# A change to a kernel

A Trainium2 kernel in raw Bass. Each change is traced through the code before it is run; then its result is given, and at the end why.

## The inputs

From the reference program:

~~~python
kernel_name = 'mk_prb_d2_jaxref_r4_9a1ab1'
~~~

The reference program's inputs, by name, type and shape:

~~~text
L0_attn_x: float32 [4, 1024, 256]
L0_attn_Wq: float32 [256, 256]
L0_attn_Wk: float32 [256, 256]
L0_attn_Wv: float32 [256, 256]
L0_ffn_Wr: float32 [256, 8]
L0_ffn_br: float32 [8]
L0_ffn_W1: float32 [8, 256, 1024]
L0_ffn_b1: float32 [8, 1024]
L0_ffn_W2: float32 [8, 1024, 256]
L0_ffn_b2: float32 [8, 256]
L1_attn_W_qkv: float32 [256, 768]
L1_attn_W_out: float32 [256, 256]
L1_ffn_W_r: float32 [256, 256]
L1_ffn_W_k: float32 [256, 256]
L1_ffn_W_v: float32 [256, 256]
L1_ffn_mu_r: float32 [256]
L1_ffn_mu_k: float32 [256]
~~~

## The kernel

This version passes the check below. Parts that the changes do not touch are left out, as marked.

~~~python
from contextlib import ExitStack
import concourse.bass as bass
from concourse import mybir
F32 = mybir.dt.float32
F32R = mybir.dt.float32r
BF16 = mybir.dt.bfloat16
I32 = mybir.dt.int32
U32 = mybir.dt.uint32
ALU = mybir.AluOpType
ACT = mybir.ActivationFunctionType
X = mybir.AxisListType.X
ds = bass.ds
P = 128
# ... lines 14 to 20 left out
        self.B, self.T, self.D = x.shape
        self.E, _, self.H = W1.shape
        self.N = self.B * self.T
        self.DC = self.D // P
        self.HC = self.H // P
        self.BT = self.T // P
# ... lines 27 to 31 left out
def constants(nc, s):
    ctx = s.ctx
    def sb(name, shape, dt=F32):
        return ctx.enter_context(nc.sbuf_tensor(name, shape, dt))
# ... lines 36 to 51 left out
    s.rows_loaded = [ctx.enter_context(nc.semaphore(f"rows_loaded{u}")) for u in range(2)]
    s.later_loaded = ctx.enter_context(nc.semaphore("later_loaded"))
    s.gathered = [ctx.enter_context(nc.semaphore(f"gathered{u}")) for u in range(s.BT)]
    s.raw_loaded = [ctx.enter_context(nc.semaphore(f"raw_loaded{n}")) for n in range(2)]
    s.projecting = [ctx.enter_context(nc.semaphore(n)) for n in (
        "xh_ready", "xl_ready", "proj_mm", "proj_hi", "proj_lo")]
    s.attending = [ctx.enter_context(nc.semaphore(n)) for n in (
        "score_mm", "max_done", "prob_ready", "prob_turned", "pT_hi", "pT_lo", "pv_mm", "inv_done", "attended")]
    s.ps = ctx.enter_context(nc.psum_tensor("ps", [P, 8, 512], F32))
# ... lines 61 to 75 left out
def norm_route_attend(nc, s, x, Wq, Wk, Wv, Wr, br, b1, W1, W2, xn_rows, dispatched):
    B, BT, NT, D, DC, E, K, T, M, MT = s.B, s.BT, s.NT, s.D, s.DC, s.E, s.K, s.T, s.M, s.MT
    ps = s.ps
    with ExitStack() as ctx:
        def sb(name, shape, dt=F32):
            return ctx.enter_context(nc.sbuf_tensor(name, shape, dt))
        def sem(name):
            return ctx.enter_context(nc.semaphore(name))
# ... lines 84 to 116 left out
        x_loaded = [sem(f"x_loaded{n}") for n in range(len(UNITS))]
        w_loaded, small_loaded = sem("w_loaded"), sem("small_loaded")
        const_ready, zero_ready, zero_filled = sem("const_ready"), sem("zero_ready"), sem("zero_filled")
        padded = sem("padded")
        wh_ready, wl_ready = sem("wh_ready"), sem("wl_ready")
        w_turned, wqkT_ready, folded, ah_ready, al_ready = (sem(n) for n in (
            "w_turned", "wqkT_ready", "folded", "ah_ready", "al_ready"))
        b1_turned, b1_ready = sem("b1_turned"), sem("b1_ready")
        stats_done, mv_done, std_done, rstd_done, xn_ready = (sem(n) for n in (
            "stats_done", "mv_done", "std_done", "rstd_done", "xn_ready"))
        xn_stored = [sem(f"xn_stored{u}") for u in range(2)]
        turned, xnT_ready, lgT_mm, lgT_ready, lg_turned, lg_ready = (sem(n) for n in (
            "turned", "xnT_ready", "lgT_mm", "lgT_ready", "lg_turned", "lg_ready"))
        step = sem("step")
        centered, exp_done, picked, counted, routed = (sem(n) for n in (
            "centered", "exp_done", "picked", "counted", "routed"))
        row_loaded = [sem(f"row_loaded{u}") for u in range(4)]
        scattered = [sem(f"scattered{u}") for u in range(4)]
        xh_ready, xl_ready, proj_mm, proj_hi, proj_lo = s.projecting
        score_mm, max_done, prob_ready, prob_turned, pT_hi, pT_lo, pv_mm, inv_done, attended = s.attending
# ... lines 137 to 145 left out
        NPROJ = NZ + BT // 2
# ... lines 147 to 188 left out
        def _(pool):
# ... lines 190 to 192 left out
            pool.memset(s.ident[:, :], 0.0).then_inc(const_ready, 1)
            pool.memset(ident_b[:, :], 0.0).then_inc(const_ready, 1)
            pool.memset(above[:, :], 0.0).then_inc(const_ready, 1)
            pool.memset(earlier[:, :], 1.0).then_inc(const_ready, 1)
            pool.memset(ones[:, :], 1.0).then_inc(const_ready, 1)
            pool.memset(s.eps[:, :], EPS).then_inc(const_ready, 1)
            pool.iota(tile_no[:, :], [[1, MT + 1]], base=0, channel_multiplier=0,
                      allow_small_or_imprecise_dtypes=True).then_inc(const_ready, 1)
            pool.iota(rank8[:, :], [[-1, E]], base=E, channel_multiplier=0,
                      allow_small_or_imprecise_dtypes=True).then_inc(const_ready, 1)
            pool.wait_ge(const_ready, 8)
            for m in (s.ident, ident_b):
                pool.affine_select(out=m[:, :], in_=m[:, :], compare_op=ALU.not_equal, fill=1.0, base=0,
                                   pattern=[[-1, P]], channel_multiplier=1).then_inc(const_ready, 1)
            pool.affine_select(out=above[:, :], in_=above[:, :], compare_op=ALU.is_ge, fill=MASKED, base=0,
                               pattern=[[-1, P]], channel_multiplier=1).then_inc(const_ready, 1)
            pool.affine_select(out=earlier[:, :], in_=earlier[:, :], compare_op=ALU.is_gt, fill=0.0, base=0,
                               pattern=[[1, P]], channel_multiplier=-1).then_inc(const_ready, 1)
# ... lines 211 to 224 left out
        def _(pe):
            pe.wait_ge(const_ready, 12)
# ... lines 227 to 312 left out
            def attend(b, first, last):
# ... lines 314 to 336 left out
                def values(a):
# ... lines 338 to 341 left out
                    pe.wait_ge(attended, BT * b + a + 1)
# ... lines 343 to 347 left out
                for a in range(BT):
# ... lines 349 to 356 left out
                    if a == 0:
                        pe.wait_ge(attended, BT * b + 2)
# ... lines 359 to 369 left out
        def _(act):
            act.wait_ge(const_ready, 12)
# ... lines 372 to 376 left out
            def turned_out(b):
                for q in range(4):
                    act.wait_ge(turned, 4 * b + q + 1)
                    at = slice(q // 2 * 512, (q // 2 + 1) * 512)
                    act.activation(xnT(b, q % 2, at), ps[:, q, :], ACT.Copy).then_inc(xnT_ready, 1)
# ... lines 382 to 395 left out
            act.activation(s.b1T[:, :], ps[:, 7, 0:E * s.HC], ACT.Copy).then_inc(b1_ready, 1)
# ... lines 397 to 401 left out
            act.activation(wh[:, :, :], w3[:, 2], ACT.Copy).then_inc(wh_ready, 1)
# ... lines 403 to 408 left out
            act.activation(xh[:, 0], xnT_early[:, :, 0:T], ACT.Copy).then_inc(xh_ready, 1)
# ... lines 410 to 433 left out
            def attend(b, first, last):
# ... lines 435 to 441 left out
                def turned_hi(a):
                    act.wait_ge(prob_turned, BT * b + a + 1)
                    act.wait_ge(attended, BT * b + a + 1)
                    L = (ORDER[a] + 1) * P
                    act.activation(pTh[:, a % 2, 0:ORDER[a] + 1, :].rearrange("p j q -> p (j q)"),
                                   ps[:, 4:6, :].rearrange("p h k -> p (h k)")[:, 0:L], ACT.Copy).then_inc(pT_hi, 1)
# ... lines 448 to 461 left out
        def _(dve):
            V = nc.vector
            dve.sem_inc(attended, 2)
            dve.wait_ge(const_ready, 12)
# ... lines 466 to 492 left out
            for n in range(2, len(UNITS)):
                if n + 1 < len(UNITS):
                    statistics(n + 1)
                if n == len(UNITS) - 1:
# ... lines 497 to 500 left out
                    V.scalar_tensor_tensor(al[:, :, :], ps[:, 7, :].rearrange("p (c d) -> p c d", c=DC), D ** -0.5,
                                           ah[:, :, :].bitcast(F32), ALU.mult, ALU.subtract).then_inc(al_ready, 1)
# ... lines 503 to 512 left out
            def project_lo(b, results):
                for n in results:
# ... lines 515 to 519 left out
                    else:
                        at = (slice(None), slice(2 * (n - NZ), 2 * (n - NZ) + 2), slice(None))
                        V.tensor_tensor(vl[at], ps[:, bank_of(n), :].rearrange("p (j d) -> p j d", j=2),
                                        vh[at].bitcast(F32), ALU.subtract).then_inc(proj_lo, 1)
# ... lines 524 to 529 left out
            V.tensor_tensor(R[0], lg, per_tile(col[:, 0, :]), ALU.subtract).then_inc(centered, 1)
# ... lines 531 to 585 left out
            def attend(b, first, last):
# ... lines 587 to 592 left out
                def turned_lo(a):
                    dve.wait_ge(pT_hi, BT * b + a + 1)
                    n = ORDER[a] + 1
                    V.tensor_tensor(pTl[:, a % 2, 0:n, :].rearrange("p j q -> p (j q)"),
                                    ps[:, 4:6, :].rearrange("p h k -> p (h k)")[:, 0:n * P],
                                    pTh[:, a % 2, 0:n, :].rearrange("p j q -> p (j q)").bitcast(F32),
                                    ALU.subtract).then_inc(pT_lo, 1)
                def add_attention(a):
# ... lines 601 to 604 left out
                    V.scalar_tensor_tensor(x_tile(b * BT + i), ps[:, 6 + a % 2, 0:D], row_inv[:, i:i + 1],
                                           x_tile(b * BT + i), ALU.mult, ALU.add).then_inc(attended, 1)
# ... lines 607 to 637 left out
def experts(nc, s, W1, W2, b2, W_qkv, W_r, W_k, W_v, dispatched, expert_out):
    D, DC, E, H, HC, M, MT = s.D, s.DC, s.E, s.H, s.HC, s.M, s.MT
    MS = M // P
    NQ = HC // 2
    ps = s.ps
    with ExitStack() as ctx:
        def sb(name, shape, dt=F32):
            return ctx.enter_context(nc.sbuf_tensor(name, shape, dt))
        def sem(name):
            return ctx.enter_context(nc.semaphore(name))
# ... lines 648 to 658 left out
        b2_loaded, passed = sem("b2_loaded"), sem("passed")
        rows_loaded = s.rows_loaded
        w1_loaded = [s.raw_loaded[0], sem("w1_loaded_odd")]
        w2_loaded = [s.raw_loaded[1], sem("w2_loaded_odd")]
        y_stored = [sem(f"y_stored{u}") for u in range(2)]
        last_stored = sem("last_stored")
        w1_hi, w1_lo, w2_hi, w2_lo = sem("w1_hi"), sem("w1_lo"), sem("w2_hi"), sem("w2_lo")
        rows_turned, xT_hi, xT_lo = sem("rows_turned"), sem("xT_hi"), sem("xT_lo")
        up_mm, relu_done, h_hi, h_lo, down_mm, y_done = (sem(n) for n in (
# ... lines 668 to 679 left out
        def first(g):
# ... lines 681 to 765 left out
        def _(act):
            def split(g, u, q):
                cols = slice(q * H // NQ, (q + 1) * H // NQ)
                act.activation(w1h[:, u, :, cols], w1raw[u][:, :, cols], ACT.Copy).then_inc(w1_hi, 1)
# ... lines 770 to 778 left out
            def body(g, u):
# ... lines 780 to 782 left out
                for q in range(NQ):
# ... lines 784 to 789 left out
                    act.activation(hh[:, 2 * q:2 * q + 2, :], h32[:, 2 * q:2 * q + 2, :], ACT.Copy).then_inc(h_hi, 1)
# ... lines 791 to 800 left out
        def _(dve):
            V = nc.vector
            def split1(g, u, q):
                dve.wait_ge(w1_hi, NQ * (2 * g + u) + q + 1)
                cols = slice(q * H // NQ, (q + 1) * H // NQ)
                V.tensor_tensor(w1l[:, u, :, cols], w1raw[u][:, :, cols], w1h[:, u, :, cols].bitcast(F32),
                                ALU.subtract).then_inc(w1_lo, 1)
# ... lines 808 to 815 left out
            def turned_lo(g, u):
                dve.wait_ge(xT_hi, 2 * g + u + 1)
                V.tensor_tensor(xTl[:, :, :], ps[:, 6, :].rearrange("p (c m) -> p c m", c=DC),
                                xTh[:, :, :].bitcast(F32), ALU.subtract).then_inc(xT_lo, 1)
# ... lines 820 to 825 left out
            def body(g, u):
# ... lines 827 to 829 left out
                for q in range(NQ):
                    dve.wait_ge(h_hi, NQ * j + q + 1)
                    at = (slice(None), slice(2 * q, 2 * q + 2), slice(None))
                    V.tensor_tensor(hl[at], h32[at], hh[at].bitcast(F32), ALU.subtract).then_inc(h_lo, 1)
# ... lines 834 to 844 left out
                if first(g):
# ... lines 846 to 852 left out
def combine_and_layer1(nc, s, expert_out, W_out, mu_r, mu_k, rope_cos, rope_sin, out):
    B, BT, D, DC, T, K = s.B, s.BT, s.D, s.DC, s.T, s.K
    HD = rope_cos.shape[1]
    HP = P // HD
    NG = BT // 2
    LOADS = 1 + 2 * DC + 2
    HB = T // 2
    ps = s.ps
    with ExitStack() as ctx:
        def sb(name, shape, dt=F32):
            return ctx.enter_context(nc.sbuf_tensor(name, shape, dt))
        def sem(name):
            return ctx.enter_context(nc.semaphore(name))
# ... lines 866 to 869 left out
        xnT = sb("xnT1", [P, DC, T + 1])
        qk = sb("qk", [P, 2, 2, 2 * D])
        with ExitStack() as attention_only:
            def parts(name, shape):
                return [attention_only.enter_context(nc.sbuf_tensor(name + half, shape, F32R)) for half in "hl"]
            zh, zl = parts("z_last_", [P, DC, T])
# ... lines 876 to 885 stand in the diff
        rot, straight = (s.shared[:, n, :].rearrange("p (u j d) -> p u j d", u=2, j=2) for n in range(2))
        v1 = sb("v1", [P, BT, DC, P + 1])
        qT = xkT
        kv = sb("kv", [P, DC, P + HP])
        same_head, head_of = sb("same_head", [P, P]), sb("head_of", [P, HP])
        wout = sb("wout", [P, DC, D])
        wqkvh, wqkvl = sb("wqkvh", [P, DC, 3 * D], F32R), sb("wqkvl", [P, DC, 3 * D], F32R)
# ... lines 893 to 898 stand in the diff
        loaded, const_ready, weights_turned, weights_ready, passed = (sem(n) for n in (
            "loaded", "const_ready1", "weights_turned", "weights_ready", "passed1"))
        first_added, combined = sem("first_added"), sem("combined")
# ... lines 902 to 907 stand in the diff
        k_mm, k_out, squared, r_mm, gate_ready = (sem(n) for n in ("k_mm", "k_out", "squared", "r_mm", "gate_ready"))
        qT_mm, qT_ready, kv_mm, kv_ready, v_mm, gated = (sem(n) for n in (
            "qT_mm", "qT_ready", "kv_mm", "kv_ready", "v_mm", "gated"))
        nd_mm, den_clipped, den_inv, att_ready, att_turned, oT_ready = (sem(n) for n in (
            "nd_mm", "den_clipped", "den_inv", "att_ready", "att_turned", "oT_ready"))
        wh_ready, wl_ready, xh_ready, xl_ready = (sem(n) for n in ("wh_ready1", "wl_ready1", "xh_ready1", "xl_ready1"))
        out_mm, out_added, final, stored = (sem(n) for n in ("out_mm", "out_added", "final", "stored"))
        gate_added, last_final = sem("gate_added"), sem("last_final")
        kh_ready, kl_ready, proj_mm, proj_hi, proj_lo = s.projecting
        score_mm, max_done, prob_ready, prob_turned, pT_hi, pT_lo, pv_mm, inv_done, attended = s.attending
# ... lines 918 to 928 left out
        def turns(b, u):
            i, size, count = units(b)[u]
            banks = (1, 3) if isinstance(b, int) and b == 0 else (2 * u, 2 * u + 1)
            return [(c, banks[c], slice(0, size * P), slice(i * P, (i + size) * P), 2 * (count - 1) + c + 1)
# ... lines 933 to 935 left out
        LAST = B - 1
        ORDER = (7, 6, 5, 4, 3, 2, 1, 0)
        NZ = DC * (T // 512)
        NPROJ = NZ + BT // 2
        PROJECTED, ATTENDED = NPROJ * LAST, BT * LAST
# ... lines 941 to 950 left out
        block = ctx.enter_context(nc.Block())
        @block.sync
        def _(sp):
            sp.dma_start(wout[:, :, :], W_out.rearrange("(c p) e -> p c e", p=P)).then_inc(loaded, 16)
# ... lines 955 to 961 left out
            for b in range(B - 1):
                sp.wait_ge(final, NG * b + NG)
# ... lines 964 to 971 left out
        def _(pool):
            def gather_beside(b):
                beside = [(qkv_mm, NG * b + n + 1) for n in range(NG)]
                beside += [(k_mm, 4 * b + 1), (k_mm, 4 * b + 3), (r_mm, NG * b + 1), (r_mm, NG * b + 3)]
                for start, size, count in units(b):
                    pool.wait_ge(combined, count)
                    for i in range(start, start + size):
                        product, count = beside[i]
                        pool.wait_ge(product, count)
                        gather(pool, s, expert_out, b + 1, i)
            gather(pool, s, expert_out, 0, 0)
            pool.memset(same_head[:, :], 1.0).then_inc(const_ready, 1)
            pool.memset(xnT[:, :, 0:1], 0.0).then_inc(const_ready, 1)
            pool.memset(v1[:, :, :, P:P + 1], 1.0).then_inc(const_ready, 1)
            heads = same_head[:, :].rearrange("p (h f) -> p h f", f=HD)
            pool.wait_ge(const_ready, 3)
            pool.affine_select(out=heads, in_=heads, compare_op=ALU.is_ge, fill=0.0, base=0,
                               pattern=[[-HD, HP], [0, HD]], channel_multiplier=1).then_inc(const_ready, 1)
            pool.wait_ge(const_ready, 4)
            pool.affine_select(out=heads, in_=heads, compare_op=ALU.is_gt, fill=0.0, base=HD,
                               pattern=[[HD, HP], [0, HD]], channel_multiplier=-1).then_inc(const_ready, 1)
            pool.wait_ge(const_ready, 5)
            pool.tensor_copy(head_of[:, :], heads[:, :, 0]).then_inc(const_ready, 1)
            for i in range(1, BT):
                gather(pool, s, expert_out, 0, i)
            def finish(b):
                for n in range(NG):
                    if b == B - 1:
                        pool.wait_ge(gated, NG * b + n + 1)
                        pool.tensor_tensor(x_tile(b * BT + 2 * n, 2), x_tile(b * BT + 2 * n, 2),
                                           gate[:, 2 * n:2 * n + 2, :].rearrange("p j d -> p (j d)"), ALU.add
# ... lines 1003 to 1005 left out
                    pool.tensor_tensor(x_tile(b * BT + 2 * n, 2), x_tile(b * BT + 2 * n, 2),
                                       gate[:, 2 * n:2 * n + 2, :].rearrange("p j d -> p (j d)"), ALU.add
                                       ).then_inc(final, 1)
# ... lines 1009 to 1014 left out
        def _(pe):
# ... lines 1016 to 1030 left out
            def product(dst, lhsT, rhs):
                pe.matmul(dst, lhsT(0), rhs(0), start=True, stop=False)
                return pe.matmul(dst, lhsT(1), rhs(1), start=False, stop=True)
            def product_of_parts(dst, ah, al, bh, bl):
                for c in range(DC):
                    pe.matmul(dst, ah(c), bh(c), start=(c == 0), stop=False)
                    pe.matmul(dst, ah(c), bl(c), start=False, stop=False)
                    mm = pe.matmul(dst, al(c), bh(c), start=False, stop=(c == DC - 1))
                return mm
            def tile_of(i):
                return slice(i * P, (i + 1) * P)
            def half_of(h):
                return slice(h * HB, (h + 1) * HB)
# ... lines 1044 to 1047 left out
            def project(results):
                for n in results:
# ... lines 1050 to 1052 left out
                    if n < NZ:
                        m, half = n // 2, n % 2
                        pe.wait_ge(kl_ready, LAST + half + 1)
                        at = slice(half * 512, (half + 1) * 512)
                        for c in range(DC):
                            mm = three(bank, ah[:, c, tile_of(m)], al[:, c, tile_of(m)], kh[:, c, at], kl[:, c, at],
# ... lines 1059 to 1066 left out
            def scores(a):
# ... lines 1068 to 1071 left out
                for h in range((L + 511) // 512):
                    w = min(512, L - 512 * h)
                    bank, ks = ps[:, 2 * (a % 2) + h, 0:w], slice(512 * h, 512 * h + w)
                    for c in range(DC):
                        three(bank, zh[:, c, tile_of(i)], zl[:, c, tile_of(i)], kh[:, c, ks], kl[:, c, ks],
# ... lines 1077 to 1079 left out
            def turn_rows(a):
                pe.wait_ge(prob_ready, ATTENDED + a + 1)
                if a == 0:
                    pe.wait_ge(weights_ready, 1)
                if a > 0:
                    pe.wait_ge(pT_lo, ATTENDED + a)
                for j in range(ORDER[a] + 1):
                    mm = pe.transpose(ps[:, 4 + j // 4, (j % 4) * P:(j % 4 + 1) * P], prob[:, a % 2, tile_of(j)],
                                      s.ident[:, :])
                mm.then_inc(prob_turned, 1)
            def values(a):
                i = ORDER[a]
                pe.wait_ge(pT_lo, ATTENDED + a + 1)
                if a == 0:
                    pe.wait_ge(proj_lo, PROJECTED + NPROJ)
                pe.wait_ge(attended, ATTENDED + a + 1)
# ... lines 1096 to 1099 left out
            def attend_last():
                project(range(NPROJ - 1))
                scores(0)
                for a in range(BT):
# ... lines 1104 to 1106 left out
                    if a == 0:
                        pe.wait_ge(attended, ATTENDED + 2)
# ... lines 1109 to 1118 left out
            def body(b, first, last):
                pe.wait_ge(out_added, NG * b + NG - 1)
                for n in range(NG):
                    if first and n < 2:
                        pe.wait_ge(attended, ATTENDED + BT + 2)
# ... lines 1124 to 1129 left out
                    for j in range(2):
                        i = 2 * n + j
                        ah, al = (lambda c: xh[:, c, tile_of(i)]), (lambda c: xl[:, c, tile_of(i)])
                        product_of_parts(ps[:, (4 + 3 * n + j) % 8, :], ah, al,
                                         lambda c: wqkvh[:, c, 0:2 * D], lambda c: wqkvl[:, c, 0:2 * D])
# ... lines 1135 to 1148 stand in the diff
                    for j in range(2):
                        mm = product(ps[:, 4 + n, j * D:(j + 1) * D], lambda c: xrT[:, c, tile_of(2 * n + j)],
                                     lambda c: wT[:, 0, c, :])
                    mm.then_inc(r_mm, 1)
                for n in range(4):
# ... lines 1154 to 1157 left out
                    for i in range(4):
                        mm = pe.transpose(ps[:, n, tile_of(i)], feat[:, 4 * h + i, tile_of(c)], s.ident[:, :])
                    mm.then_inc(qT_mm, 1)
                pe.wait_ge(gate_ready, NG * b + 2)
                for c in range(DC):
                    for i in range(BT):
                        mm = pe.matmul(ps[:, 4 + c, 0:P + 1], feat[:, i, D + c * P:D + (c + 1) * P], v1[:, i, c, :],
                                       start=(i == 0), stop=(i == BT - 1))
                mm.then_inc(kv_mm, 1)
                def mix_values(pairs):
                    for n in pairs:
                        if n == 2:
                            pe.wait_ge(qT_ready, 4 * b + 2)
                        for j in range(2):
                            mm = product(ps[:, (6 + n) % 8, j * D:(j + 1) * D],
                                         lambda c: act_k[:, c, tile_of(2 * n + j)], lambda c: wT[:, 2, c, :])
                        mm.then_inc(v_mm, 1)
                def quotients(pairs):
                    for n in pairs:
                        if n >= 2:
                            pe.wait_ge(gated, NG * b + 2 * (n - 1))
                        for i in (2 * n, 2 * n + 1):
                            for c in range(DC):
                                mm = pe.matmul(ps[:, (2 + i) % 8, c * (P + HP):(c + 1) * (P + HP)],
                                               qT[:, c, tile_of(i)], kv[:, c, :], start=True, stop=True)
                        mm.then_inc(nd_mm, 1)
# ... lines 1184 to 1200 stand in the diff
                mix_values(range(3))
                pe.wait_ge(qT_ready, 4 * b + 4)
                pe.wait_ge(kv_ready, b + 1)
# ... lines 1204 to 1219 left out
        def _(act):
            def deviation(b, u):
                i, size, count = units(b)[u]
                act.wait_ge(mv_done, count)
                at = slice(i, i + size)
# ... lines 1225 to 1232 left out
            def turned_out(b, u):
                for c, bank, cols, tokens, count in turns(b, u):
                    act.wait_ge(turned, count)
                    at = slice(1 + tokens.start, 1 + tokens.stop)
# ... lines 1237 to 1245 stand in the diff
            def project_hi(results):
                for n in results:
                    act.wait_ge(proj_mm, PROJECTED + n + 1)
                    if n < NZ:
                        act.activation(z_half(zh, n), ps[:, bank_of(n), :], ACT.Copy).then_inc(proj_hi, 1)
                    else:
                        act.activation(v_pair(vh, n), pair_of_tiles(ps[:, bank_of(n), :]), ACT.Copy
                                       ).then_inc(proj_hi, 1)
            def softmax(a):
                i = ORDER[a]
                act.wait_ge(max_done, ATTENDED + a + 1)
                act.activation(prob[:, a % 2, 0:(i + 1) * P], score_columns(a), ACT.Exp, bias=neg_max[:, i:i + 1],
                               accum_out=row_sum[:, i:i + 1]).then_inc(prob_ready, 1)
            def turned_hi(a):
                act.wait_ge(prob_turned, ATTENDED + a + 1)
                act.wait_ge(attended, ATTENDED + a + 1)
                act.activation(pTh[:, a % 2, 0:ORDER[a] + 1, :].rearrange("p j q -> p (j q)"), turned_columns(a), ACT.Copy
                               ).then_inc(pT_hi, 1)
            for half in range(2):
                at = slice(half * 512, (half + 1) * 512)
                act.activation(kh[:, :, at], s.xnT_last[:, :, at], ACT.Copy).then_inc(kh_ready, 1)
            act.wait_ge(weights_turned, 1)
            act.activation(wT[:, :, :, :].rearrange("p n c d -> p n (c d)"), ps[:, 4:7, :], ACT.Copy
                           ).then_inc(weights_ready, 1)
            project_hi(range(NPROJ - 1))
            softmax(0)
            for a in range(BT):
# ... lines 1273 to 1275 left out
                if a == 0:
                    project_hi([NPROJ - 1])
                    act.wait_ge(s.later_loaded, 16 * 4)
                    act.activation(wqkvh[:, :, :], s.wqkv, ACT.Copy).then_inc(wh_ready, 1)
                if a == 2:
                    deviation(0, 0)
                if a == 3:
                    normalized(0, 0)
                    deviation(0, 1)
                if a == 4:
                    normalized(0, 1)
                if a == 5:
                    act.wait_ge(const_ready, 3)
                    turned_out(0, 0)
# ... lines 1290 to 1295 stand in the diff
                    act.wait_ge(summed, NG * b + n + 1 + 2)
                    act.activation(two, straight[:, n % 2], ACT.Relu, scale=-1.0).then_inc(clipped, 1)
                    act.wait_ge(clipped, NG * b + n + 1)
# ... lines 1299 to 1305 stand in the diff
                    for j in range(2):
                        bank = ps[:, (4 + 3 * n + j) % 8, :]
                        act.activation(qk[:, n % 2, j, 0:D], bank[:, 0:D], ACT.Copy, scale=HD ** -0.5)
                        act.activation(qk[:, n % 2, j, D:2 * D], bank[:, D:2 * D], ACT.Copy)
                    act.activation(v1[:, 2 * n:2 * n + 2, :, 0:P],
                                   ps[:, (6 + 3 * n) % 8, :].rearrange("p (j c f) -> p j c f", j=2, c=DC), ACT.Copy
# ... lines 1312 to 1317 stand in the diff
                    at = act_k[:, m, h * HB:(h + 1) * HB]
                    act.activation(at, ps[:, n, :], ACT.Relu).then_inc(k_out, 1)
                def square(n):
                    act.wait_ge(k_out, 4 * b + n + 1)
                    m, h = n // 2, n % 2
                    at = act_k[:, m, h * HB:(h + 1) * HB]
                    act.activation(at, at, ACT.Square).then_inc(squared, 1)
                relu(0)
# ... lines 1326 to 1333 stand in the diff
                                   ).then_inc(gate_ready, 1)
                for n in range(4):
                    square(n)
                for n in range(4):
                    act.wait_ge(qT_mm, 4 * b + n + 1)
                    h, c = n // 2, n % 2
                    act.activation(qT[:, c, h * HB:(h + 1) * HB], ps[:, n, :], ACT.Copy).then_inc(qT_ready, 1)
                if not last:
                    for u in range(2):
                        deviation(b + 1, u)
                        normalized(b + 1, u)
# ... lines 1345 to 1351 stand in the diff
                    turned_out(b + 1, 1)
            sequences(act, body)
        @block.vector
        def _(dve):
# ... lines 1356 to 1358 left out
            def turned_lo(b, u):
                for c, _, _, tokens, count in turns(b, u):
                    dve.wait_ge(xh_ready, count)
                    V.tensor_tensor(xl[:, c, tokens], xnT[:, c, 1 + tokens.start:1 + tokens.stop],
                                    xh[:, c, tokens].bitcast(F32), ALU.subtract).then_inc(xl_ready, 1)
# ... lines 1364 to 1384 left out
            def scales(b, u):
                i, size, count = units(b)[u]
                at = slice(i, i + size)
# ... lines 1388 to 1392 left out
            def project_lo(results):
                for n in results:
                    dve.wait_ge(proj_hi, PROJECTED + n + 1)
                    if n < NZ:
                        V.tensor_tensor(z_half(zl, n), ps[:, bank_of(n), :], z_half(zh, n).bitcast(F32), ALU.subtract
                                        ).then_inc(proj_lo, 1)
                    else:
                        V.tensor_tensor(v_pair(vl, n), pair_of_tiles(ps[:, bank_of(n), :]), v_pair(vh, n).bitcast(F32),
                                        ALU.subtract).then_inc(proj_lo, 1)
            def row_max(a):
                i = ORDER[a]
                dve.wait_ge(score_mm, ATTENDED + a + 1)
                V.tensor_reduce(neg_max[:, i:i + 1], score_columns(a), X, ALU.max, negate=True).then_inc(max_done, 1)
            def rows_lo(a):
                dve.wait_ge(pT_hi, ATTENDED + a + 1)
                n = ORDER[a] + 1
                V.tensor_tensor(pTl[:, a % 2, 0:n, :].rearrange("p j q -> p (j q)"), turned_columns(a),
                                pTh[:, a % 2, 0:n, :].rearrange("p j q -> p (j q)").bitcast(F32), ALU.subtract
                                ).then_inc(pT_lo, 1)
            def add_attention(a):
                i = ORDER[a]
                V.reciprocal(row_inv[:, i:i + 1], row_sum[:, i:i + 1]).then_inc(inv_done, 1)
                dve.wait_ge(inv_done, ATTENDED + a + 1)
                dve.wait_ge(pv_mm, ATTENDED + a + 1)
                V.scalar_tensor_tensor(x_tile(LAST * BT + i), ps[:, 6 + a % 2, 0:D], row_inv[:, i:i + 1],
                                       x_tile(LAST * BT + i), ALU.mult, ALU.add).then_inc(attended, 1)
# ... lines 1419 to 1425 left out
            for a in range(BT):
# ... lines 1427 to 1429 left out
                if a == 0:
                    project_lo([NPROJ - 1])
                    dve.wait_ge(wh_ready, 1)
                    V.tensor_tensor(wqkvl[:, :, :], s.wqkv, wqkvh[:, :, :].bitcast(F32), ALU.subtract
# ... lines 1434 to 1448 left out
            def body(b, first, last):
                def mix(dst, m, scaled, done):
                    dve.wait_ge(scaled, b + 1)
                    for c in range(DC):
                        op = V.scalar_tensor_tensor(dst[:, c, :], xnT[:, c, 0:T], rest_of_mu[:, m, c:c + 1],
                                                    dst[:, c, :], ALU.mult, ALU.add)
                    op.then_inc(done, 1)
                def turn_by_position(n):
# ... lines 1457 to 1466 left out
                    for half in range(2):
                        to = slice(half * HD // 2, (half + 1) * HD // 2)
                        fro = slice((1 - half) * HD // 2, (2 - half) * HD // 2)
# ... lines 1470 to 1478 left out
                    V.scalar_tensor_tensor(two, straight[:, n % 2], 0.0, two, ALU.max, ALU.add).then_inc(feat_done, 1)
                mix(xkT, 1, k_scaled, k_mixed)
                mix(xrT, 0, r_scaled, r_mixed)
# ... lines 1482 to 1487 stand in the diff
                    dve.wait_ge(v_mm, NG * b + n + 1)
                    at = gate[:, 2 * n:2 * n + 2, :]
                    V.tensor_tensor(at, pair_of_tiles(ps[:, (6 + n) % 8, :]), at, ALU.mult).then_inc(gated, 1)
                def divide(n):
                    dve.wait_ge(nd_mm, NG * b + n + 1)
                    two = slice((2 + 2 * n) % 8, (2 + 2 * n) % 8 + 2)
# ... lines 1494 to 1498 left out
                    for j in range(2):
                        op = V.tensor_tensor(att[:, 2 * n + j, :].rearrange("p (c h f) -> p c h f", c=DC, f=HD),
# ... lines 1501 to 1515 left out
                if not last:
                    scales(b + 1, 1)
                divide(0)
# ... lines 1519 to 1526 stand in the diff
                    dve.wait_ge(out_mm, NG * b + n + 1)
                    if last:
                        dve.wait_ge(gate_added, n + 1)
                    V.tensor_tensor(x_tile(b * BT + 2 * n, 2), x_tile(b * BT + 2 * n, 2), ps[:, 4 + n, :], ALU.add
                                    ).then_inc(last_final if last else out_added, 1)
                if not last:
                    turned_lo(b + 1, 1)
            dve.wait_ge(loaded, 16 * LOADS)
# ... lines 1535 to 1540 stand in the diff
    xn_rows = nc.dram_tensor("xn_rows", [s.N, s.D], F32, kind="Internal").ap()
    dispatched = nc.dram_tensor("dispatched", [s.MT * s.M, s.D], F32, kind="Internal").ap()
    expert_out = nc.dram_tensor("expert_out", [s.MT * s.M, s.D], F32, kind="Internal").ap()
    with ExitStack() as ctx:
# ... lines 1545 to 1557 left out
def _rope_tables(T, D):
# ... lines 1559 to 1561 left out
    freqs = (_np.arange(T, dtype=_np.float32)[:, None] * inv.astype(_np.float32)[None, :]).astype(_np.float32)
# ... lines 1563 to 1565 left out
def kernel(**inputs):
# ... lines 1567 to 1570 left out
    _, T, D = inputs["L0_attn_x"].shape
    cos, sin = _rope_tables(T, D)
# ... lines 1573 to 1581 left out
~~~

## The check

Each version is built for the chip and then run in the instruction-level simulator with its race detector on. The run must end, and the outputs must be finite and agree with the reference within bounds. A version can fail by a data race, a semaphore race, a deadlock, NaN or inf, wrong values, a read of memory that it has not written, or a refusal by the build. The simulator fills memory that was never written with NaN and refuses most reads of bytes that still belong to an earlier tile.

## Change 1, to the kernel above

~~~diff
--- before.py
+++ after.py
@@ -876,10 +876,14 @@
             kh, kl = parts("key_last_", [P, DC, T])
             vh, vl = parts("v_last_", [P, BT, D])
             pTh, pTl = parts("pT_last_", [P, 2, BT, P])
-        xkT, xrT = sb("xkT", [P, DC, T]), sb("xrT", [P, DC, T])
+        xkT = sb("xkT", [P, DC, T])
         feat = sb("feat", [P, BT, 2 * D])
-        act_k, gate = sb("act_k", [P, DC, T]), sb("gate", [P, BT, D])
-        oT, att = sb("oT", [P, DC, T]), sb("att", [P, BT, D])
+        with ExitStack() as shares_with_halves:
+            xrT, act_k, gate, att = (shares_with_halves.enter_context(nc.sbuf_tensor(n, [P, 8 * D], F32)) for n in (
+                "xrT", "act_k", "gate", "att"))
+        xrT, act_k = (a[:, :].rearrange("p (c t) -> p c t", c=DC) for a in (xrT, act_k))
+        gate, att = (a[:, :].rearrange("p (i d) -> p i d", d=D) for a in (gate, att))
+        oTl, oTh, xkh, xkl = (sb(n, [P, DC, T], F32R) for n in ("oTl", "oTh", "xkh", "xkl"))
         prob = qk[:, :, :, :].rearrange("p u j e -> p u (j e)")
         ah, al, wh, wl = (s.folded[:, n] for n in range(4))
         row_sum, row_inv, neg_max = sb("row_sum1", [P, BT]), sb("row_inv1", [P, BT]), sb("neg_max1", [P, BT])
@@ -893,6 +897,8 @@
         xh = sb("xh1", [P, DC, T], F32R)
         xl = s.folded[:, :, :, :].rearrange("p n c d -> p (n c d)").rearrange("p (c t) -> p c t", c=DC)
         wT = sb("wT", [P, 3, DC, D])
+        wkh, wkl = sb("wkh", [P, DC, D], F32R), sb("wkl", [P, DC, D], F32R)
+        wouth, woutl = sb("wouth", [P, DC, D], F32R), sb("woutl", [P, DC, D], F32R)
         mu, rest_of_mu = sb("mu", [P, 2, DC]), sb("rest_of_mu", [P, 2, DC])
         cos, sin = sb("cos", [P, BT, HD]), sb("sin", [P, BT, HD])
         den = sb("den", [P, 2, 2, DC, HP])
@@ -902,6 +908,8 @@
         stats_done, mv_done, std_done, rstd_done, shift_done, xn_ready = (sem(n) for n in (
             "stats_done1", "mv_done1", "std_done1", "rstd_done1", "shift_done1", "xn_ready1"))
         turned, xnT_ready, mu_ready = sem("turned1"), sem("xnT_ready1"), sem("mu_ready")
+        wk_hi, wk_lo, wout_hi, wout_lo, xk_hi, xk_lo, oT_lo = (sem(n) for n in (
+            "wk_hi", "wk_lo", "wout_hi", "wout_lo", "xk_hi", "xk_lo", "oT_lo"))
         k_scaled, r_scaled, k_mixed, r_mixed = sem("k_scaled"), sem("r_scaled"), sem("k_mixed"), sem("r_mixed")
         qkv_mm, qkv_out, rotated, straight_done, summed, clipped, exp_done, feat_done = (sem(n) for n in (
             "qkv_mm", "qkv_out", "rotated", "straight_done", "summed", "clipped", "exp_done1", "feat_done"))
@@ -1135,14 +1143,16 @@
                         mm = product_of_parts(ps[:, (6 + 3 * n) % 8, j * D:(j + 1) * D], ah, al,
                                               lambda c: wqkvh[:, c, 2 * D:3 * D], lambda c: wqkvl[:, c, 2 * D:3 * D])
                     mm.then_inc(qkv_mm, 1)
-                pe.wait_ge(k_mixed, b + 1)
+                pe.wait_ge(wk_lo, 1)
+                pe.wait_ge(xk_lo, b + 1)
                 pe.wait_ge(qkv_out, NG * b + 2)
                 for n in range(4):
                     m, h = n // 2, n % 2
                     if n == 2:
                         pe.wait_ge(qkv_out, NG * b + 3)
-                    product(ps[:, n, :], lambda c: wT[:, 1, c, tile_of(m)], lambda c: xkT[:, c, half_of(h)]
-                            ).then_inc(k_mm, 1)
+                    product_of_parts(ps[:, n, :], lambda c: wkh[:, c, tile_of(m)], lambda c: wkl[:, c, tile_of(m)],
+                                     lambda c: xkh[:, c, half_of(h)], lambda c: xkl[:, c, half_of(h)]
+                                     ).then_inc(k_mm, 1)
                 pe.wait_ge(r_mixed, b + 1)
                 pe.wait_ge(qkv_out, NG * b + 4)
                 for n in range(NG):
@@ -1184,17 +1194,19 @@
                 def turn_attention(h):
                     pe.wait_ge(att_ready, NG * b + 2 * (h + 1))
                     if h:
-                        pe.wait_ge(oT_ready, 4 * b + 2)
+                        pe.wait_ge(oT_lo, 4 * b + 2)
                     for c in range(DC):
                         for i in range(4):
                             mm = pe.transpose(ps[:, 2 + c, tile_of(i)], att[:, 4 * h + i, tile_of(c)], s.ident[:, :])
                         mm.then_inc(att_turned, 1)
                 def project_out(h):
-                    pe.wait_ge(oT_ready, 4 * b + 2 * (h + 1))
+                    pe.wait_ge(wout_lo, 1)
+                    pe.wait_ge(oT_lo, 4 * b + 2 * (h + 1))
                     for n in (2 * h, 2 * h + 1):
                         for j in range(2):
-                            mm = product(ps[:, 4 + n, j * D:(j + 1) * D], lambda c: oT[:, c, tile_of(2 * n + j)],
-                                         lambda c: wout[:, c, :])
+                            mm = product_of_parts(ps[:, 4 + n, j * D:(j + 1) * D], lambda c: oTh[:, c, tile_of(2 * n + j)],
+                                                  lambda c: oTl[:, c, tile_of(2 * n + j)],
+                                                  lambda c: wouth[:, c, :], lambda c: woutl[:, c, :])
                         mm.then_inc(out_mm, 1)
                 pe.wait_ge(squared, 4 * b + 4)
                 pe.wait_ge(gate_ready, NG * b + NG)
@@ -1237,9 +1249,11 @@
                     act.activation(xnT[:, c, at], ps[:, bank, cols], ACT.Copy).then_inc(xnT_ready, 1)
                     act.wait_ge(xnT_ready, count)
                     act.activation(xh[:, c, tokens], xnT[:, c, at], ACT.Copy).then_inc(xh_ready, 1)
-            def scaled(b):
+            def scaled(b, first):
                 act.wait_ge(xnT_ready, all_turned(b))
                 for dst, m, done in ((xkT, 1, k_scaled), (xrT, 0, r_scaled)):
+                    if m == 0 and not first:
+                        act.wait_ge(out_mm, NG * b)
                     for c in range(DC):
                         op = act.activation(dst[:, c, :], xnT[:, c, 1:T + 1], ACT.Identity, scale=mu[:, m, c:c + 1])
                     op.then_inc(done, 1)
@@ -1290,6 +1304,9 @@
                 if a == 6:
                     turned_out(0, 1)
             act.wait_ge(loaded, 16 * LOADS)
+            act.wait_ge(weights_ready, 1)
+            act.activation(wkh[:, :, :], wT[:, 1], ACT.Copy).then_inc(wk_hi, 1)
+            act.activation(wouth[:, :, :], wout[:, :, :], ACT.Copy).then_inc(wout_hi, 1)
             def body(b, first, last):
                 def features(n):
                     two = feat[:, 2 * n:2 * n + 2, :]
@@ -1299,7 +1316,7 @@
                     act.activation(two, two, ACT.Exp, scale=-1.0).then_inc(exp_done, 1)
                 if not first:
                     act.wait_ge(nd_mm, NG * b)
-                scaled(b)
+                scaled(b, first)
                 for n in range(NG):
                     act.wait_ge(qkv_mm, NG * b + n + 1)
                     act.wait_ge(summed, NG * b + n + 1)
@@ -1312,6 +1329,13 @@
                                    ).then_inc(qkv_out, 1)
                     if n > 0:
                         features(n - 1)
+                    if n == 1:
+                        act.wait_ge(k_mixed, b + 1)
+                        if not first:
+                            act.wait_ge(final, NG * b)
+                        for c in range(DC):
+                            op = act.activation(xkh[:, c, :], xkT[:, c, :], ACT.Copy)
+                        op.then_inc(xk_hi, 1)
                 def relu(n):
                     act.wait_ge(k_mm, 4 * b + n + 1)
                     m, h = n // 2, n % 2
@@ -1326,8 +1350,6 @@
                 features(NG - 1)
                 for n in range(1, 4):
                     relu(n)
-                if not first:
-                    act.wait_ge(final, NG * b)
                 for n in range(NG):
                     act.wait_ge(r_mm, NG * b + n + 1)
                     act.activation(gate[:, 2 * n:2 * n + 2, :], pair_of_tiles(ps[:, 4 + n, :]), ACT.Sigmoid
@@ -1345,7 +1367,7 @@
                 for m in range(4):
                     h, c = m // 2, m % 2
                     act.wait_ge(att_turned, 4 * b + m + 1)
-                    act.activation(oT[:, c, h * HB:(h + 1) * HB], ps[:, 2 + c, :], ACT.Copy).then_inc(oT_ready, 1)
+                    act.activation(oTh[:, c, h * HB:(h + 1) * HB], ps[:, 2 + c, :], ACT.Copy).then_inc(oT_ready, 1)
                 if not last:
                     act.wait_ge(r_mixed, b + 1)
                     turned_out(b + 1, 0)
@@ -1482,6 +1504,11 @@
                 turn_by_position(0)
                 for n in range(1, NG):
                     turn_by_position(n)
+                    if n == 1:
+                        dve.wait_ge(xk_hi, b + 1)
+                        for c in range(DC):
+                            op = V.tensor_tensor(xkl[:, c, :], xkT[:, c, :], xkh[:, c, :].bitcast(F32), ALU.subtract)
+                        op.then_inc(xk_lo, 1)
                     feature(n - 1)
                 feature(NG - 1)
                 def apply_gate(n):
@@ -1519,8 +1546,15 @@
                 divide(1)
                 apply_gate(2)
                 apply_gate(3)
+                def turned_att_lo(h):
+                    for c in range(DC):
+                        dve.wait_ge(oT_ready, 4 * b + 2 * h + c + 1)
+                        at = (slice(None), c, slice(h * HB, (h + 1) * HB))
+                        V.tensor_tensor(oTl[at], ps[:, 2 + c, :], oTh[at].bitcast(F32), ALU.subtract).then_inc(oT_lo, 1)
                 divide(2)
+                turned_att_lo(0)
                 divide(3)
+                turned_att_lo(1)
                 for n in range(NG):
                     if n == NG - 1 and not last:
                         turned_lo(b + 1, 0)
@@ -1535,6 +1569,10 @@
             V.tensor_scalar(rest_of_mu[:, :, :], mu[:, :, :], -1.0, 1.0, ALU.mult, ALU.add).then_inc(mu_ready, 1)
             dve.wait_ge(mu_ready, 1)
             dve.wait_ge(const_ready, 6)
+            dve.wait_ge(wk_hi, 1)
+            V.tensor_tensor(wkl[:, :, :], wT[:, 1], wkh[:, :, :].bitcast(F32), ALU.subtract).then_inc(wk_lo, 1)
+            dve.wait_ge(wout_hi, 1)
+            V.tensor_tensor(woutl[:, :, :], wout[:, :, :], wouth[:, :, :].bitcast(F32), ALU.subtract).then_inc(wout_lo, 1)
             sequences(dve, body)
 def build(nc, t, out):
     s = Shapes(t["L0_attn_x"], t["L0_ffn_W1"])
~~~

### Trace

1. Hunks in order.
- 876: `xrT, act_k, gate, att` move into a stack `shares_with_halves` that closes at once. `oT` goes; `oTl, oTh, xkh, xkl` (F32R) are allocated after the close.
- 893: `wkh, wkl, wouth, woutl` are added.
- 902: seven semaphores are added.
- 1135: the key mix uses split parts, waiting on `wk_lo`, `xk_lo`.
- 1184: the output projection uses split parts, waiting on `wout_lo`, `oT_lo`; banks 2, 3 and 4+n.
- 1237, 1299: `scaled` takes `first` and adds a wait on `out_mm`.
- 1290: ACT writes `wkh`, `wouth`.
- 1312: ACT writes `xkh` at n == 1.
- 1326: the `final` wait leaves the gate loop for the place before `xkh`.
- 1345: ACT writes `oTh`.
- 1482, 1519, 1535: DVE writes `xkl`, `oTl`, `wkl`, `woutl`.

2. Shapes. `wT` is [P, 3, DC, D] and is filled from three banks, `ps[:, 4:7, :]`, so DC*D = 512; with DC = D/128 that gives D = 256, DC = 2. `ORDER` has eight entries, so BT = 8, T = 1024. Then `[P, DC, T]`, `[P, BT, D]`, `[P, 8*D]` and `[P, 2, BT, P]` are all 2048 elements, 8192 bytes per partition.

3. Do the four new overlays pair up? The stack closes with `xrT, act_k, gate, att` of 8192 bytes each, and four tensors of 8192 bytes follow. So `oTl` lies on `xrT`, `oTh` on `act_k`, `xkh` on `gate`, `xkl` on `att`. The rearranges give [P, 2, 1024] and [P, 8, 256], as the uses need. The pairing is intended and exact.

4. Are those four shared lifetimes ordered?
- `xkh` over `gate`: ACT writes after `act.wait_ge(final, NG * b)`, so the previous gate has been added. ACT rewrites `gate` with Sigmoid after `r_mm`, later in PE order than the `k_mm` matmuls that read `xkh`, and relu(3) has waited `4 * b + 4`.
- `xkl` over `att`: DVE writes it in body b, after waiting `out_mm` of the previous body, which follows the transposes of `att`. The next `att` write waits on `nd_mm`, after `k_mm`.
- `oTl` over `xrT`: the next `scaled` waits `out_mm, NG * b` before writing `xrT`.
- `oTh` over `act_k`: the write waits on `att_turned`; the exact place of the last `mix_values` is not printed.
The printed waits cover the visible pairs.

5. New wait cycle at n == 1? ACT's `xk_hi` needs `k_mixed`, which DVE issues before `turn_by_position(0)`. DVE waits for `xk_hi` after `turn_by_position(1)`, and ACT reaches it after `qkv_out` 2 and `features(0)`. DVE's `feature(0)` comes after, and nothing on the ACT side needs it first. PE then waits `xk_lo`. In `turn_attention(1)`, `oT_lo` 2 comes from `turned_att_lo(0)`, fed by `oT_ready` 2, which needs `att_turned` 2. The chain closes without a circle.

6. What lies under the tensors after `attention_only` closes? That stack holds `zh, zl, kh, kl, vh, vl, pTh, pTl`: 8 × 8192 = 65536 bytes. Before, `xkT` 8192 + `xrT` 8192 + `feat` 16384 + `act_k` 8192 + `gate` 8192 + `oT` 8192 + `att` 8192 = 65536, an exact cover. So `row_sum1` and everything after began past `pTl`.

7. After the change the cover is `xkT` 8192 + `feat` 16384 + four shared slots 32768 = 57344. That is 8192 short: the region of `pTl`, bytes 57344 to 65535, is free when the next allocations come. Those are `row_sum1, row_inv1, neg_max1` ([P, 8], 32 bytes each) and then `v1`, [P, 8, 2, 129] = 8256 bytes. With the same reuse of freed space that both overlays depend on, the three statistics take the first 96 bytes of `pTl` and `v1` the rest plus 160 bytes past it. `wkh` to `woutl` add 4 × 2048 = 8192, so the total use is about unchanged; space is no concern.

8. Are those names live during the last attention? Yes. `softmax(a)` reads `bias=neg_max[:, i:i + 1]` and writes `accum_out=row_sum[:, i:i + 1]`; `add_attention` writes `row_inv`. Meanwhile `rows_lo(a)` writes `pTl[:, a % 2, 0:n, :]`. At a = 0, n = 8, so bytes 0 to 4095 of `pTl` are written, all three statistics included. `row_sum[:, 7]`, written by `softmax(0)`, is still needed by `add_attention(0)`, while PE reads `pTl` in `values(0)`.

9. What of `v1`? Pool issues `pool.memset(v1[:, :, :, P:P + 1], 1.0)` near its start. The first ones column lies at 96 + 512 = 608 and then every 516 bytes, all but the tail inside `pTl`. Is that memset ordered with `rows_lo(0)`? DVE's wait there is `dve.wait_ge(pT_hi, ATTENDED + a + 1)`. ACT's `turned_hi(0)` waits on `prob_turned` and `attended`, not on `const_ready`. ACT first waits `const_ready, 3` at a == 5, and DVE's `const_ready, 6` comes after attention. The trip-start lines 1419-1429 are left out. On the printed lines, the Pool write and the DVE write of the same bytes have no order.

10. A second unordered pair: DVE's `row_inv` write in `add_attention(a)` hits bytes 32 to 63 of `pTl`'s slot 0, which PE's `values(a)` reads for even a. That reciprocal waits on nothing printed before it; `pv_mm` is waited only afterwards. At a = 0 the Trainium skill's statement that the engines are independent and synchronise only through semaphores leaves this pair open too.

11. Even with a lucky order, `pTl` at a = 1, 2, ... overwrites the ones columns of `v1`, which are set once and used for the denominators, so values would be wrong as well.

12. Weights: `wkh` is read from `wT` after `weights_ready`, `wouth` from `wout` after `loaded`. DVE's `wkl` reads `wT` behind `wk_hi`, so both are written first.

13. Ranking: the overlay of step 7 comes into play at the start of the last attention, before any new split runs. The unordered Pool/DVE writes and the DVE/PE pair would be met before any comparison of values. The forecast is a data race in SBUF between `pTl` and `v1` or the row statistics.

Verdict before the run: it fails with a data race (chance of passing: 6 in 100).

### Result

The version failed with a data race.

~~~text
RaceCondition: Single-core race (core 0)
WRITE(pT_last_l) without proper synchronization with prior op WRITE(v1) which is Pool instruction #128, but this WRITE is only synchronized with Pool instructions through #123.
Prior Instruction I-3953 :  PL Memset out=[dt.float32@v1_set+128:[[2064, 128], [129, 16]]] mode=Const constant=1065353216  update:S[const_ready1]++1
Current Instruction I-6129 : DVE TensorTensor wait:S[pT_hi]>=25 out=[dt.float32r@pT_last_l_set:[[2048, 128], [1, 1024]]] in=[dt.float32@ps_set+2048:[[4096, 128], [1, 1024]], dt.float32@pT_last_h_set:[[2048, 128], [1, 1024]]] op=AluOpType.subtract  update:S[pT_lo]++1
~~~

## Trying a fix

Step 9 found it: `S[pT_hi]>=25` is `rows_lo(0)` with ATTENDED = 24, and Pool's Memset is the ones column, `v1_set+128`. Moving the four 2048-byte weight halves fills the 8192-byte hole; ACT's two early writes there then need all of `attended`.

~~~diff
--- before.py
+++ after.py
@@ -885,4 +885,6 @@
         gate, att = (a[:, :].rearrange("p (i d) -> p i d", d=D) for a in (gate, att))
         oTl, oTh, xkh, xkl = (sb(n, [P, DC, T], F32R) for n in ("oTl", "oTh", "xkh", "xkl"))
+        wkh, wkl = sb("wkh", [P, DC, D], F32R), sb("wkl", [P, DC, D], F32R)
+        wouth, woutl = sb("wouth", [P, DC, D], F32R), sb("woutl", [P, DC, D], F32R)
         prob = qk[:, :, :, :].rearrange("p u j e -> p u (j e)")
         ah, al, wh, wl = (s.folded[:, n] for n in range(4))
@@ -898,6 +900,4 @@
         xl = s.folded[:, :, :, :].rearrange("p n c d -> p (n c d)").rearrange("p (c t) -> p c t", c=DC)
         wT = sb("wT", [P, 3, DC, D])
-        wkh, wkl = sb("wkh", [P, DC, D], F32R), sb("wkl", [P, DC, D], F32R)
-        wouth, woutl = sb("wouth", [P, DC, D], F32R), sb("woutl", [P, DC, D], F32R)
         mu, rest_of_mu = sb("mu", [P, 2, DC]), sb("rest_of_mu", [P, 2, DC])
         cos, sin = sb("cos", [P, BT, HD]), sb("sin", [P, BT, HD])
@@ -1306,4 +1306,5 @@
             act.wait_ge(loaded, 16 * LOADS)
             act.wait_ge(weights_ready, 1)
+            act.wait_ge(attended, ATTENDED + BT + 2)
             act.activation(wkh[:, :, :], wT[:, 1], ACT.Copy).then_inc(wk_hi, 1)
             act.activation(wouth[:, :, :], wout[:, :, :], ACT.Copy).then_inc(wout_hi, 1)
~~~

The cover is 65536 bytes again, so the statistics and `v1` start past `pTl`. The halves lie on `pTl`; the new wait puts ACT's writes after every `pv_mm`, and DVE's follow `wk_hi` and `wout_hi`. `attended` reaches ATTENDED + BT + 2 without later ACT work, so no circle appears. The total matches the kernel before the change. The remaining risk is a second fault in the new overlays, such as `oTh` over `act_k`, whose neighbours are partly left out. Chance of passing: 80 in 100.

The patched version passed the check.

The run confirms that the fault is gone and that the added wait closes no circle; the patched version was not run on a chip. It cures the fault and keeps all the splits. It gives up an overlap: ACT may no longer split the weights while the last `add_attention` is outstanding. `wkh`, over slot 0, needs only the reads up to a = 6, so its wait is slightly wide. No run tested the move without that wait, so its need rests on the printed lines alone.

## Why change 1 failed

The deciding rule is that engines are independent and order their accesses only through semaphores, as the Trainium skill's architecture overview states. Before the change no semaphore was needed between these two writes: seven tensors with `oT` and `att` among them covered the freed region exactly, so `v1` lay past `pTl`.

A chip would be harmed (not run): an early memset loses most of its ones to `pTl`, and `rows_lo(0)` likely overwrites `row_sum[:, 7]` before it is used.

The trace in hindsight. The forecast was right. Steps 6, 7 and 9 decided it, and the message confirms the pair of step 9 at a = 0. Step 9 rested partly on the left-out loop start, and the message closes that doubt. Step 5 rested on left-out lines of `turn_by_position` and `feature`; the patched version keeps those waits and ends. Steps 8 and 10, the statistics over `pTl`, were not reported and stay likely; the patched version fills the 8192 bytes with the four weight halves, so it lacks that fault. Step 4 left the place of the last `mix_values` open; the patched version keeps `oTh` over `act_k` and passes. Step 11 was not run.

To carry over. When a change removes or folds tensors that covered a freed region, add up the cover again and see which later allocations slide into it, then check every early write to those, such as a one-time memset by another engine, against the old tenant's last use.
